# A change to a kernel

A Trainium2 kernel in Tile for eight cores. Each change is traced through the code before it is run; then its result is given, and at the end why.

## The inputs

From the reference program:

~~~python
kernel_name = 'mk_adaln_d2_jaxref_r8_f9ac0c'
~~~

The reference program's inputs, by name, type and shape, before any split over the cores:

~~~text
L0_attn_J: bfloat16 [4, 1024, 128]
L0_attn_W_Q: bfloat16 [128, 128]
L0_attn_W_K: bfloat16 [128, 128]
L0_attn_gamma: bfloat16 [128]
L0_attn_beta: bfloat16 [128]
L0_ffn_gate_w: bfloat16 [8, 128]
L0_ffn_gate_b: bfloat16 [8]
L0_ffn_w1: bfloat16 [8, 128, 512]
L0_ffn_b1: bfloat16 [8, 512]
L0_ffn_w2: bfloat16 [8, 512, 128]
L0_ffn_b2: bfloat16 [8, 128]
L0_c: bfloat16 [4, 128]
L0_wmod: bfloat16 [128, 768]
L1_attn_W_emb: bfloat16 [2048, 128]
L1_attn_W_anchor: bfloat16 [64, 64]
L1_attn_W_out: bfloat16 [128, 1024]
L1_attn_b_out: bfloat16 [128]
L1_ffn_w1_w: bfloat16 [512, 128]
L1_ffn_w1_s: bfloat16 [512]
L1_ffn_w2_w: bfloat16 [512, 128]
L1_ffn_w2_s: bfloat16 [512]
L1_ffn_h1_w: bfloat16 [512, 512]
L1_ffn_h1_s: bfloat16 [512]
L1_ffn_h2_w: bfloat16 [512, 512]
L1_ffn_h2_s: bfloat16 [512]
L1_ffn_w3_w: bfloat16 [128, 512]
L1_ffn_w3_s: bfloat16 [128]
L1_c: bfloat16 [4, 128]
L1_wmod: bfloat16 [128, 768]
~~~

## The kernel

This version passes the check below. Lines that stand in the diff are not repeated here, as marked.

~~~python
import math
from contextlib import ExitStack
import concourse.bass as bass
import concourse.tile as tile
from concourse import mybir
from concourse.libnrt import PhysicalAddress, get_dma_mask_from_physical, logical_to_physical_core_id
from concourse.masks import make_identity
F32 = mybir.dt.float32
BF16 = mybir.dt.bfloat16
ALU = mybir.AluOpType
ACTF = mybir.ActivationFunctionType
AX = mybir.AxisListType
EPS = 1e-5
GROUP = [list(range(8))]
DEL = 0.125
CST = 1.0 / (128.0 * DEL)
def input_shard_spec():
    ab = ("core_a", "core_b", "hbm")[:2]
    return {
        "L0_attn_J": (ab, None, None),
        "L0_c": (ab, None),
        "L1_c": (ab, None),
    }
def kernel(tc: tile.TileContext, ins: dict, outs: list) -> None:
    nc = tc.nc
    with ExitStack() as es:
        es.enter_context(nc.allow_low_precision("bf16 activations"))
        es.enter_context(nc.allow_non_contiguous_dma("small loads"))
        cp = es.enter_context(tc.tile_pool(name="const", bufs=1))
        wp = es.enter_context(tc.tile_pool(name="work", bufs=1))
        sp = es.enter_context(tc.tile_pool(name="small", bufs=2))
        rp = es.enter_context(tc.tile_pool(name="rot", bufs=3))
        front = ExitStack()
        pools = [front.enter_context(tc.tile_pool(name="psumf", bufs=1, space=bass.MemoryType.PSUM))]
        V, A, G, P = nc.vector, nc.scalar, nc.gpsimd, nc.tensor
        def pu():
            return pools[-1].tile([128, 1024], F32, name="pu", bufs=3)
        def py():
            return pools[-1].tile([128, 512], F32, name="py", bufs=8 if len(pools) == 1 else 2)
        def pyb():
            return pools[-1].tile([128, 1024], BF16, name="py", bufs=8 if len(pools) == 1 else 2)
        def sc_(a, b):
            return slice(a * b, a * b + b)
        J = ins["L0_attn_J"]
        crow = cp.tile([1, 2, 128], BF16, name="crow")
        wmod = [cp.tile([128, 768], BF16, name=f"wmod{l}") for l in range(2)]
        A.dma_start(out=crow[:, 0, :], in_=ins["L0_c"][:, :])
        A.dma_start(out=wmod[0][:], in_=ins["L0_wmod"][:, :])
        S_ = nc.sync
        half = S_.partition_id() % 2
        x0 = wp.tile([128, 8, 128], BF16, name="x0")
        for i in range(2):
            off = half * 512 if i == 0 else (1 - half) * 512
            S_.dma_start(out=x0[:, i * 4 : i * 4 + 4, :],
                         in_=J[0, bass.ds(off, 512), :].rearrange("(p t) d -> p t d", t=4))
        wq = cp.tile([128, 128], BF16, name="wq")
# ... lines 57 to 91 stand in the diff
        S_.dma_start(out=stageB[1:2, :], in_=row("L1_ffn_w3_s"))
        for i, k in enumerate(["w1_s", "w2_s", "h1_s", "h2_s"]):
            S_.dma_start(out=stageB[2 + 4 * i : 6 + 4 * i, :], in_=row("L1_ffn_" + k))
        fw = cp.tile([128, 2, 4, 128], BF16, name="fw")
        fh = cp.tile([128, 2, 4, 512], BF16, name="fh")
        fw3 = cp.tile([128, 512], BF16, name="fw3")
        for i, k in enumerate(["w1_w", "w2_w"]):
            S_.dma_start(out=fw[:, i, :, :], in_=ins["L1_ffn_" + k][:, :].rearrange("(c p) i -> p c i", p=128))
        for i, k in enumerate(["h1_w", "h2_w"]):
            S_.dma_start(out=fh[:, i, :, :], in_=ins["L1_ffn_" + k][:, :].rearrange("(c p) i -> p c i", p=128))
        S_.dma_start(out=fw3[:], in_=ins["L1_ffn_w3_w"][:, :])
        ones = cp.tile([128, 512], BF16, name="ones")
        V.memset(ones[:], 1.0)
        one11 = cp.tile([1, 1], BF16, name="one11")
        V.memset(one11[:], 1.0)
        warm = cp.tile([1, 1], F32, name="warm")
        A.activation(warm[:], one11[:], ACTF.Gelu)
        ident = cp.tile([128, 128], BF16, name="ident")
        make_identity(nc, ident[:])
        mhalf = cp.tile([128, 8], F32, name="mhalf")
# ... lines 112 to 127 stand in the diff
            for _ in range(n):
# ... lines 129 to 145 stand in the diff
                    P.matmul(cl[:, j : j + 1], lhsT=wmod[l][:, sc_(j, 128)], rhs=sc[:, s_ : s_ + 1],
# ... lines 147 to 172 stand in the diff
                self.st, self.mv, self.ve, self.rs, self.nb = (t_("st_", [T, 6]), t_("mv_", [T, 2]), t_("ve_", [T]),
# ... lines 174 to 189 stand in the diff
                V.tensor_scalar(out, self.src(t), self.mv[:, t, 0:1], self.rs[:, t : t + 1], ALU.subtract, ALU.mult)
# ... lines 191 to 211 stand in the diff
        A.copy(Mm[:], Mm_p[:, 0:128])
        Z_p = py()
# ... lines 214 to 241 stand in the diff
            P.transpose(hT_p[:, sc_(t, 128)], h0[:, t, :], ident[:])
# ... lines 243 to 285 stand in the diff
        gg0 = cp.tile([128, 128], F32, name="gg0")
        A.copy(gg0[:], rw_p[:, 0:128])
        gb0h = cp.tile([128, 128], BF16, name="gb0h")
        A.copy(gb0h[:], rw_p[:, 128:256])
        xf = py()
        P.matmul(xf[:], lhsT=ident[:], rhs=x0[:, 0:4, :].rearrange("p t d -> p (t d)"), start=True, stop=False)
        P.matmul(xf[:], lhsT=ones[:, 0:128], rhs=bt(dg0[:, 1, :], 4), start=False, stop=True)
        dga1 = cp.tile([128, 128], BF16, name="dga1")
        Wc0 = cp.tile([128, 1024], BF16, name="Wc0")
        Wc = cp.tile([128, 1024], BF16, name="Wc")
        woT = cp.tile([128, 8, 128], BF16, name="woT")
        U0 = cp.tile([128, 16, 128], BF16, name="U0")
        U = cp.tile([128, 16, 128], BF16, name="U")
        def prep_wab():
            wa_p = pyb()
            P.transpose(wa_p[0:64, 0:64], wanc[:], ident[0:64, 0:64])
            P.transpose(wa_p[64:128, 64:128], wanc[:], ident[0:64, 0:64])
            A.mul(wab[0:64, 0:64], wa_p[0:64, 0:64], 0.125)
            A.mul(wab[64:128, 64:128], wa_p[64:128, 64:128], 0.125)
        def prep_wc0(i):
            u = py()
            for k in range(4):
                P.matmul(u[:, sc_(k, 128)], lhsT=wemb[:, i * 4 + k, :], rhs=wab[:], start=True, stop=True)
            A.copy(Wc0[:, sc_(i, 512)], u[:])
        def prep_wc(i):
            u = py()
            P.matmul(u[:], lhsT=MTa1[:], rhs=Wc0[:, sc_(i, 512)], start=True, stop=True)
            A.copy(Wc[:, sc_(i, 512)], u[:])
        def prep_wo(i):
            u = py()
            for k in range(4):
                P.matmul(u[:, sc_(k, 128)], lhsT=wout[:, sc_(i * 4 + k, 128)], rhs=dga1[:], start=True, stop=True)
            A.copy(woT[:, sc_(i, 4), :].rearrange("p k o -> p (k o)"), u[:])
        def prep_u0(i, q):
            u = py()
            for k in range(4):
                h = i * 8 + k * 2 + q
                r = sc_(q, 64)
# ... lines 324 to 334 stand in the diff
        Lc = LN(4, "c", lambda t: x1[:, t, :])
        xn1 = wp.tile([128, 4, 128], BF16, name="xn1")
        h1T = wp.tile([128, 512], BF16, name="h1T")
        def center(t):
            V.scalar_tensor_tensor(an[:, t, :], in0=Lb.src(t), scalar=Lb.mv[:, t, 0:1], in1=gg0[:], op0=ALU.subtract,
                                   op1=ALU.mult)
# ... lines 341 to 393 stand in the diff
        gss = [None] * 8
# ... lines 395 to 411 stand in the diff
        top = sp.tile([128, 4, 8], F32, name="top")
        idx = sp.tile([128, 4, 8], mybir.dt.uint32, name="idx")
        for t in range(4):
            V.max(top[:, t, :], g[:, t, :])
        dd = sp.tile([128, 4], F32, name="dd")
        V.tensor_tensor(dd[:], top[:, :, 1], top[:, :, 0], ALU.subtract)
        ex = sp.tile([128, 4], F32, name="ex")
        G.tensor_tensor(ex[:], ebase[:], dd[:], ALU.pow)
        for e in range(2, 8):
            scale_w2(e)
        b2s = cp.tile([8, 128], BF16, name="b2s")
        V.tensor_tensor(b2s[:], b2[:], gb0h[0:8, :], ALU.mult)
        for t in range(4):
            V.max_index(idx[:, t, :], top[:, t, :], g[:, t, :])
        idf = sp.tile([128, 4, 8], F32, name="idf")
        V.tensor_copy(idf[:], idx[:])
        w01 = sp.tile([128, 4, 2], F32, name="w01")
        V.tensor_scalar(w01[:, :, 0], ex[:], 1.0, None, ALU.add)
        V.reciprocal(w01[:, :, 0], w01[:, :, 0])
        V.tensor_tensor(w01[:, :, 1], ex[:], w01[:, :, 0], ALU.mult)
        wt = wp.tile([128, 4, 8], F32, name="wt")
        wt2 = wp.tile([128, 4, 8], F32, name="wt2")
        for w_, j in ((wt, 0), (wt2, 1)):
            V.tensor_tensor(w_[:], iota8[:].unsqueeze(1).to_broadcast([128, 4, 8]),
                            idf[:, :, j : j + 1].to_broadcast([128, 4, 8]), ALU.is_equal)
            V.tensor_tensor(w_[:], w_[:], w01[:, :, j : j + 1].to_broadcast([128, 4, 8]), ALU.mult)
        V.tensor_tensor(wt[:], wt[:], wt2[:], ALU.add)
        wtb = wp.tile([128, 4, 8], BF16, name="wtb")
        V.tensor_copy(wtb[:], wt[:])
        x2 = wp.tile([128, 4, 128], F32, name="x2")
        Ld = LN(4, "d", lambda t: x2[:, t, :])
        def down_mm(e, y, ts):
            for t in ts:
                for c in range(4):
                    P.matmul(y[:, sc_(t, 128)], lhsT=gss[e][:, c, sc_(t, 128)], rhs=W2s[:, e * 4 + c, :],
                             start=(c == 0), stop=(c == 3))
        def down_acc(e, y, ts):
            for t in ts:
                V.scalar_tensor_tensor(x2[:, t, :], in0=y[:, sc_(t, 128)], scalar=wt[:, t, e : e + 1],
                                       in1=(x1 if e == 0 else x2)[:, t, :], op0=ALU.mult, op1=ALU.add)
        dgs = cp.tile([128, 17, 128], BF16, name="dgs")
        fwT = cp.tile([128, 2, 512], BF16, name="fwT")
        fhT = cp.tile([128, 2, 4, 512], BF16, name="fhT")
        fw3T = cp.tile([128, 4, 128], BF16, name="fw3T")
        bob = cp.tile([128, 128], BF16, name="bob")
        def prep_dgs():
            p = pyb()
            P.transpose(p[:, 0:18], stageB[:], ident[0:18, 0:18])
            colB = cp.tile([128, 19], F32, name="colB")
            V.tensor_copy(colB[:, 0:18], p[:, 0:18])
            V.tensor_tensor(colB[:, 18:19], colB[:, 1:2], g1[:, 1:2], ALU.mult)
            for i in range(17):
                G.tensor_scalar(dgs[:, i, :], ident[:], colB[:, 2 + i : 3 + i], None, ALU.mult)
            G.tensor_copy(bob[:], colB[:, 0:1].to_broadcast([128, 128]))
        def prep_fw():
            u = pu()
            for i in range(2):
                for c in range(4):
                    P.matmul(u[:, i * 512 + c * 128 : i * 512 + (c + 1) * 128], lhsT=fw[:, i, c, :],
                             rhs=dgs[:, i * 4 + c, :], start=True, stop=True)
            A.copy(fwT[:].rearrange("p a b -> p (a b)"), u[:])
        def prep_fh(l, i2):
            u = pu()
            for i in range(2):
                for c in range(4):
                    P.matmul(u[:, i * 512 + c * 128 : i * 512 + (c + 1) * 128], lhsT=fh[:, l, c, sc_(i2 * 2 + i, 128)],
                             rhs=dgs[:, 8 + l * 4 + c, :], start=True, stop=True)
            A.copy(fhT[:, l, i2 * 2 : i2 * 2 + 2, :].rearrange("p a b -> p (a b)"), u[:])
        def prep_fw3():
            u = pu()
            for i in range(4):
                P.matmul(u[:, sc_(i, 128)], lhsT=fw3[:, sc_(i, 128)], rhs=dgs[:, 16, :], start=True, stop=True)
            A.copy(fw3T[:].rearrange("p a b -> p (a b)"), u[:, 0:512])
        for e in range(7):
            y = py()
            down_mm(e, y, range(4))
            if e < 6:
                ups(e + 2)
            down_acc(e, y, range(4))
            if e == 0:
                wT_p = pyb()
                for t in range(4):
                    P.transpose(wT_p[0:8, sc_(t, 128)], wtb[:, t, :], ident[:])
                wT = wp.tile([8, 512], BF16, name="wT")
                V.tensor_copy(wT[:], wT_p[0:8, 0:512])
            if e == 1:
                bp = py()
                for t in range(4):
                    P.matmul(bp[:, sc_(t, 128)], lhsT=wT[:, sc_(t, 128)], rhs=b2s[:], start=True, stop=True)
                V.tensor_tensor(x2[:], x2[:], bp[:].rearrange("p (t d) -> p t d", t=4), ALU.add)
# ... lines 502 to 516 stand in the diff
        h2T = wp.tile([128, 4, 128], BF16, name="h2T")
# ... lines 518 to 524 stand in the diff
                P.transpose(p[:, sc_(t, 128)], h2[:, t, :], ident[:])
            A.copy(h2T[:, 2 * i : 2 * i + 2, :].rearrange("p a b -> p (a b)"), p[:, i * 256 : i * 256 + 256])
        Ls, nms, Es = [None] * 4, [None] * 4, [None] * 4
        def lg_mm(t):
            L = pu()
            Ls[t] = L
            for q in range(2):
                P.matmul(L[:, sc_(q, 512)], lhsT=h2T[:, t, :], rhs=Wc[:, sc_(q, 512)], start=True, stop=True)
        def lg_max(t):
# ... lines 534 to 546 stand in the diff
            A.activation(E[:].rearrange("p h a -> p (h a)"), Ls[t][:], ACTF.Exp)
        def norm(t):
            E = Es[t]
            z1 = sp.tile([128, 16, 32], BF16, name="z1")
            V.tensor_tensor(z1[:], E[:, :, 0:32], E[:, :, 32:64], ALU.add)
            Z = sp.tile([128, 16], F32, name="Z", bufs=4)
            V.tensor_reduce(Z[:], z1[:], AX.X, ALU.add)
            R = sp.tile([128, 16], F32, name="R", bufs=4)
            V.reciprocal(R[:], Z[:])
            (V if t == 3 else G).tensor_tensor(attn[:, t, :].rearrange("p (h a) -> p h a", a=64), E[:],
                                               R[:].unsqueeze(2).to_broadcast([128, 16, 64]), ALU.mult)
        def accum(t):
            for q in range(2):
                P.matmul(TT[:, sc_(q, 512)], lhsT=h2[:, t, :], rhs=attn[:, t, sc_(q, 512)], start=(t == 0), stop=(t == 3))
        def atrans(t):
            p = pyb()
            for k in range(8):
                P.transpose(p[:, sc_(k, 128)], attn[:, t, sc_(k, 128)], ident[:])
            A.copy(aT[:, t, :, :].rearrange("p k n -> p (k n)"), p[:])
        shape_h2(0)
        lg_mm(0)
        shape_h2(1)
# ... lines 569 to 582 stand in the diff
        TT = pu()
        accum(0)
        atrans(0)
        norm(2)
        accum(1)
        atrans(1)
        norm(3)
        accum(2)
        accum(3)
        order.close()
        order.enter_context(tc.manual_schedule(engines={ET.PE, ET.Activation, ET.DVE}))
        mineF = wp.tile([128, 512], F32, name="mineF")
        mine = mineF[:].bitcast(BF16)
        theirsF = wp.tile([128, 512], F32, name="theirsF")
        theirs = theirsF[:].bitcast(BF16)
        A.copy(mine[:, 0:512], TT[:, 0:512])
        V.tensor_copy(mine[:, 512:1024], TT[:, 512:1024])
        with tc.collective(replica_groups=GROUP, alternate_barrier_sems=True, shared_outs=[theirsF[:]], sems=1) as cc:
            for arm in tc.SwitchCoreId([mybir.EngineType.Pool], n=128):
                peer = PhysicalAddress.from_phys(logical_to_physical_core_id(arm.logical ^ 1, arm.node_id_4),
                                                 node_id=arm.node_id_4)
                cc.remote_dma(theirsF[:], mineF[:], remote_sem=cc.sems[0], pid=peer.pnc, routing_id=peer.rid,
                              dma_engine_mask=0xFFFF)
            cc.wait_inc(cc.sems[0], 16, acquire=[theirsF[:]])
        P_p = pu()
        S_p = py()
        def anchors(s_, src):
            for k in range(8):
                P.matmul(S_p[:, k : k + 1], lhsT=src[:, sc_(k, 128)], rhs=cst_c[:], start=(s_ == 0 and k == 0),
                         stop=(s_ == 1 and k == 7), skip_group_check=True)
            for k in range(8):
                for j in range(2):
                    P.matmul(P_p[64 * j : 64 * j + 64, sc_(k, 128)], lhsT=src[:, sc_(2 * k + j, 64)], rhs=U[:, 2 * k + j, :],
                             start=(s_ == 0 and k % 4 == 0), stop=(s_ == 1 and k % 4 == 3), skip_group_check=True)
# ... lines 617 to 633 stand in the diff
        h3T = wp.tile([128, 512], BF16, name="h3T")
        Le = LN(4, "e", lambda t: x3[:, t, :])
        for i in range(2):
            yp = py()
            for t in (2 * i, 2 * i + 1):
                P.matmul(yp[:, sc_(t, 128)], lhsT=bob[:], rhs=dga1[:], start=True, stop=False)
                for k in range(8):
# ... lines 641 to 647 stand in the diff
        f2 = wp.tile([128, 2, 4, 256], BF16, name="f2")
        f3 = wp.tile([128, 2, 4, 256], BF16, name="f3")
        fl = lambda ap: ap.rearrange("p c n -> p (c n)")
        sgs = [None, None]
        def ffn_norm(i):
            p = pyb()
            for t in (2 * i, 2 * i + 1):
                Le.plain(xn3[:, t, :], t)
                P.transpose(p[:, sc_(t, 128)], xn3[:, t, :], ident[:])
# ... lines 657 to 664 stand in the diff
            for c in range(4):
                P.matmul(b_p[:, sc_(c, 256)], lhsT=fwT[:, 1, sc_(c, 128)], rhs=h3T[:, sc_(i, 256)], start=True, stop=True)
            s_ = sp.tile([128, 1024], BF16, name="s_")
            A.activation(s_[:], a_p[:], ACTF.Silu)
# ... lines 669 to 681 stand in the diff
        outv = outs[0].rearrange("b n d -> (b n d)").rearrange("(r p f) -> p r f", r=8, p=128)
        def ffn_out(i, cc):
            o_p = py()
            for t in range(2):
                for c in range(4):
# ... lines 687 to 707 stand in the diff
        ffn_gate(0)
        ffn_in(1)
        ffn_gate(1)
        ffn_h(0, 0, f1, f2)
        ffn_h(1, 0, f1, f2)
        ffn_h(0, 1, f2, f3)
        ffn_h(1, 1, f2, f3)
        with tc.collective(replica_groups=GROUP, alternate_barrier_sems=True, shared_outs=[every[:]], sems=2) as cc:
            ffn_out(0, cc)
            ffn_out(1, cc)
        order.close()
~~~

## The check

Each version is built for the chip and then run in the instruction-level simulator with its race detector on. The run must end, and the outputs must be finite and agree with the reference within bounds. A version can fail by a data race, a semaphore race, a deadlock, NaN or inf, wrong values, a read of memory that it has not written, or a refusal by the build. The simulator fills memory that was never written with NaN and refuses most reads of bytes that still belong to an earlier tile. Tile gives a tile its slot at its first write; tiles of one tag take their slots in the order in which the code first writes them, while other ready work may be reordered; a deadlock over slots is found when the kernel is built.

## Change 1, to the kernel above

~~~diff
--- before.py
+++ after.py
@@ -57,35 +57,34 @@
         wk = cp.tile([128, 128], BF16, name="wk")
         S_.dma_start(out=wq[:], in_=ins["L0_attn_W_Q"][:, :])
         S_.dma_start(out=wk[:], in_=ins["L0_attn_W_K"][:, :])
-        b1r = cp.tile([1, 4096], BF16, name="b1r")
-        S_.dma_start(out=b1r[:], in_=ins["L0_ffn_b1"][:, :].rearrange("e h -> (e h)").rearrange("(o n) -> o n", o=1))
-        W1 = cp.tile([128, 8, 512], BF16, name="W1")
-        def load_w1(e):
-            S_.dma_start(out=W1[:, e : e + 4, :], in_=ins["L0_ffn_w1"][e : e + 4, :, :].rearrange("e d h -> d e h"))
-        load_w1(0)
-        stageA = cp.tile([10, 128], BF16, name="stageA")
+        stageA = cp.tile([42, 128], BF16, name="stageA")
         stageB = cp.tile([18, 128], BF16, name="stageB")
         row = lambda k: ins[k][:].rearrange("(c p) -> c p", p=128)
         S_.dma_start(out=stageA[0:1, :], in_=row("L0_attn_gamma"))
         S_.dma_start(out=stageA[1:2, :], in_=row("L0_attn_beta"))
+        S_.dma_start(out=crow[:, 1, :], in_=ins["L1_c"][:, :])
         S_.dma_start(out=stageA[2:10, :], in_=ins["L0_ffn_gate_w"][:, :])
-        load_w1(4)
-        S_.dma_start(out=crow[:, 1, :], in_=ins["L1_c"][:, :])
-        gbr = cp.tile([1, 8], BF16, name="gbr")
-        S_.dma_start(out=gbr[:], in_=ins["L0_ffn_gate_b"][:].rearrange("(o d) -> o d", o=1))
+        S_.dma_start(out=stageA[10:42, :], in_=ins["L0_ffn_b1"][:, :].rearrange("e (c p) -> (e c) p", p=128))
+        S_.dma_start(out=wmod[1][:], in_=ins["L1_wmod"][:, :])
         wanc = cp.tile([64, 64], BF16, name="wanc")
         S_.dma_start(out=wanc[:], in_=ins["L1_attn_W_anchor"][:, :])
-        S_.dma_start(out=wmod[1][:], in_=ins["L1_wmod"][:, :])
         wout = cp.tile([128, 1024], BF16, name="wout")
         S_.dma_start(out=wout[:], in_=ins["L1_attn_W_out"][:, :])
+        W1 = cp.tile([128, 8, 512], BF16, name="W1")
+        def load_w1(e):
+            S_.dma_start(out=W1[:, e : e + 4, :], in_=ins["L0_ffn_w1"][e : e + 4, :, :].rearrange("e d h -> d e h"))
         wemb = cp.tile([128, 16, 128], BF16, name="wemb")
         wembr = ins["L1_attn_W_emb"][:, :].rearrange("(k p) c -> p k c", p=128)
         S_.dma_start(out=wemb[:, 0:8, :], in_=wembr[:, 0:8, :])
+        load_w1(0)
         S_.dma_start(out=wemb[:, 8:16, :], in_=wembr[:, 8:16, :])
+        gbr = cp.tile([1, 8], BF16, name="gbr")
+        S_.dma_start(out=gbr[:], in_=ins["L0_ffn_gate_b"][:].rearrange("(o d) -> o d", o=1))
+        load_w1(4)
         W2 = cp.tile([128, 8, 4, 128], BF16, name="W2")
         for e in range(0, 8, 4):
-            S_.dma_start(out=W2[:, e : e + 4, :, :].rearrange("p e c d -> p e (c d)"),
-                         in_=ins["L0_ffn_w2"][e : e + 4, :, :].rearrange("e (p c) d -> p e (c d)", c=4))
+            S_.dma_start(out=W2[:, e : e + 4, :, :].rearrange("p e c d -> p (e c) d"),
+                         in_=ins["L0_ffn_w2"][e : e + 4, :, :].rearrange("e (c p) d -> p (e c) d", p=128))
         b2 = cp.tile([8, 128], BF16, name="b2")
         S_.dma_start(out=b2[:], in_=ins["L0_ffn_b2"][:, :])
         S_.dma_start(out=stageB[0:1, :], in_=row("L1_attn_b_out"))
@@ -112,16 +111,14 @@
         G.memset(mhalf[:], -0.5)
         ebase = cp.tile([128, 4], F32, name="ebase")
         G.memset(ebase[:], math.e)
-        cst_r = cp.tile([1, 128], BF16, name="cst_r")
-        V.memset(cst_r[:], CST)
         cst_c = cp.tile([128, 1], BF16, name="cst_c")
         V.memset(cst_c[:], CST)
         wab = cp.tile([128, 128], BF16, name="wab")
-        V.memset(wab[:], 0.0)
+        G.memset(wab[:], 0.0)
         iota8 = cp.tile([128, 8], F32, name="iota8")
         G.iota(iota8[:], pattern=[[1, 8]], base=0, channel_multiplier=0, allow_small_or_imprecise_dtypes=True)
         sel = cp.tile([16, 16, 64], BF16, name="sel")
-        V.memset(sel[:], 1.0)
+        G.memset(sel[:], 1.0)
         G.affine_select(out=sel[:], in_=sel[:], pattern=[[1, 16], [0, 64]], compare_op=ALU.is_equal, fill=0.0,
                         base=0, channel_multiplier=-1)
         def heat(ap, n):
@@ -129,17 +126,23 @@
                 P.matmul(ap, lhsT=ones[:, 0:128], rhs=ones[:], start=True, stop=True)
         def bt(ap, n):
             return ap.unsqueeze(1).to_broadcast([128, n, 128])
+        def run(*lists):
+            lists = [list(l) for l in lists]
+            while any(lists):
+                for l in lists:
+                    if l:
+                        l.pop(0)()
         def mods_pe(l):
             cl = py()
             P.matmul(cl[:, 6:7], lhsT=crow[:, l, :], rhs=one11[:], start=True, stop=True)
             th = sp.tile([128, 1], F32, name="th")
             A.activation(th[:], cl[:, 6:7], ACTF.Tanh, scale=0.5)
             scf = sp.tile([128, 1], F32, name="scf")
-            V.scalar_tensor_tensor(scf[:], in0=th[:], scalar=1.0, in1=cl[:, 6:7], op0=ALU.add, op1=ALU.mult)
             sc = sp.tile([128, 2], BF16, name="sc")
-            V.tensor_copy(sc[:, 0:1], scf[:])
-            V.tensor_tensor(sc[:, 1:2], scf[:], sc[:, 0:1], ALU.subtract)
-            return cl, sc
+            ops = [lambda: V.scalar_tensor_tensor(scf[:], in0=th[:], scalar=1.0, in1=cl[:, 6:7], op0=ALU.add, op1=ALU.mult),
+                   lambda: V.tensor_copy(sc[:, 0:1], scf[:]),
+                   lambda: V.tensor_tensor(sc[:, 1:2], scf[:], sc[:, 0:1], ALU.subtract)]
+            return cl, sc, ops
         def mods_mm(l, cl, sc):
             for j in range(6):
                 for s_ in range(2):
@@ -147,26 +150,25 @@
                              start=(s_ == 0), stop=(s_ == 1))
         def mods_cols(l, cl):
             mc = cp.tile([128, 6], F32, name=f"mc{l}")
-            V.tensor_scalar(mc[:], cl[:, 0:6], 0.5, None, ALU.mult)
             D = cp.tile([128, 2], F32, name=f"D{l}")
-            V.tensor_scalar(D[:], mc[:, 1::3], 1.0, None, ALU.add)
-            o = cp.tile([128, 2], F32, name=f"o{l}")
-            V.scalar_tensor_tensor(o[:], in0=D[:], scalar=-DEL, in1=mc[:, 0::3], op0=ALU.mult, op1=ALU.add)
-            V.tensor_scalar(o[:], o[:], CST, None, ALU.mult)
-            return mc, D, o
-        def shiftT(D, o, j, name):
-            m = cp.tile([128, 128], BF16, name=name)
-            V.tensor_scalar(m[:], ident[:], D[:, j : j + 1], o[:, j : j + 1], ALU.mult, ALU.add)
-            return m
+            o = cp.tile([128, 1], F32, name=f"o{l}")
+            m = cp.tile([128, 128], BF16, name=f"MTa{l}")
+            ops = [lambda: V.tensor_scalar(mc[:], cl[:, 0:6], 0.5, None, ALU.mult),
+                   lambda: V.tensor_scalar(D[:], mc[:, 1::3], 1.0, None, ALU.add),
+                   lambda: V.scalar_tensor_tensor(o[:], in0=D[:, 0:1], scalar=-DEL, in1=mc[:, 0:1], op0=ALU.mult,
+                                                  op1=ALU.add),
+                   lambda: V.tensor_scalar(o[:], o[:], CST, None, ALU.mult),
+                   lambda: V.tensor_scalar(m[:], ident[:], D[:, 0:1], o[:], ALU.mult, ALU.add)]
+            return mc, D, m, ops
         def clampg(mc, l):
             src = mc[:, 2::3]
             sg = sp.tile([128, 2], F32, name="sg")
-            V.tensor_scalar(sg[:], src, 0.0, 2.0, ALU.is_ge, ALU.mult)
-            V.tensor_scalar(sg[:], sg[:], -1.0, None, ALU.add)
             g = cp.tile([128, 2], F32, name=f"g{l}")
-            V.tensor_tensor(g[:], src, sg[:], ALU.mult)
-            V.scalar_tensor_tensor(g[:], in0=g[:], scalar=0.25, in1=sg[:], op0=ALU.max, op1=ALU.mult)
-            return g
+            ops = [lambda: V.tensor_scalar(sg[:], src, 0.0, 2.0, ALU.is_ge, ALU.mult),
+                   lambda: V.tensor_scalar(sg[:], sg[:], -1.0, None, ALU.add),
+                   lambda: V.tensor_tensor(g[:], src, sg[:], ALU.mult),
+                   lambda: V.scalar_tensor_tensor(g[:], in0=g[:], scalar=0.25, in1=sg[:], op0=ALU.max, op1=ALU.mult)]
+            return g, ops
         class LN:
             def __init__(self, T, name, src):
                 t_ = lambda n, w: sp.tile([128] + w, F32, name=n + name, bufs=1)
@@ -174,16 +176,16 @@
                                                                t_("rs_", [T]), t_("nb_", [T]))
                 self.src = src
             def stats(self, a, b):
-                for t in range(a, b):
-                    V.bn_stats(self.st[:, t, :], self.src(t))
-                for t in range(a, b):
-                    V.bn_aggr(self.mv[:, t, :], self.st[:, t, :])
-                V.tensor_scalar(self.ve[:, a:b], self.mv[:, a:b, 1], EPS, None, ALU.add)
-                G.tensor_tensor(self.rs[:, a:b], self.ve[:, a:b], mhalf[:, 0 : b - a], ALU.pow)
+                bn = lambda t: lambda: V.bn_stats(self.st[:, t, :], self.src(t))
+                ag = lambda t: lambda: V.bn_aggr(self.mv[:, t, :], self.st[:, t, :])
+                def fin():
+                    V.tensor_scalar(self.ve[:, a:b], self.mv[:, a:b, 1], EPS, None, ALU.add)
+                    G.tensor_tensor(self.rs[:, a:b], self.ve[:, a:b], mhalf[:, 0 : b - a], ALU.pow)
+                return [bn(t) for t in range(a, b)] + [ag(t) for t in range(a, b)] + [fin]
             def shift(self, a, b):
-                V.scalar_tensor_tensor(self.nb[:, a:b], in0=self.mv[:, a:b, 0], scalar=-1.0, in1=self.rs[:, a:b],
-                                       op0=ALU.mult, op1=ALU.mult)
-                V.tensor_scalar(self.nb[:, a:b], self.nb[:, a:b], DEL, None, ALU.add)
+                return [lambda: V.scalar_tensor_tensor(self.nb[:, a:b], in0=self.mv[:, a:b, 0], scalar=-1.0,
+                                                       in1=self.rs[:, a:b], op0=ALU.mult, op1=ALU.mult),
+                        lambda: V.tensor_scalar(self.nb[:, a:b], self.nb[:, a:b], DEL, None, ALU.add)]
             def shifted(self, out, t):
                 V.tensor_scalar(out, self.src(t), self.rs[:, t : t + 1], self.nb[:, t : t + 1], ALU.mult, ALU.add)
             def plain(self, out, t):
@@ -191,21 +193,17 @@
         ET = mybir.EngineType
         order = ExitStack()
         order.enter_context(tc.manual_schedule(engines={ET.PE, ET.Activation, ET.DVE, ET.Pool}))
-        hp = py()
-        heat(hp[:], 4)
-        cl0, sc0 = mods_pe(0)
-        heat(hp[:], 3)
+        cl0, sc0, ops = mods_pe(0)
         mods_mm(0, cl0, sc0)
         L0 = LN(8, "a", lambda t: x0[:, t, :])
-        L0.stats(0, 2)
-        mc0, D0, o0 = mods_cols(0, cl0)
-        MTa0 = shiftT(D0, o0, 0, "MTa0")
         BT_p = py()
         P.matmul(BT_p[:, 0:128], lhsT=wk[:], rhs=wq[:], start=True, stop=True)
         BT = wp.tile([128, 128], BF16, name="BT")
         A.copy(BT[:], BT_p[:, 0:128])
-        L0.stats(2, 4)
-        MTb0 = shiftT(D0, o0, 1, "MTb0")
+        run(ops, L0.stats(0, 2))
+        mc0, D0, MTa0, ops = mods_cols(0, cl0)
+        g0, ops2 = clampg(mc0, 0)
+        run(L0.stats(2, 4), ops)
         Mm_p = pyb()
         P.transpose(Mm_p[:, 0:128], MTa0[:], ident[:])
         Mm = wp.tile([128, 128], BF16, name="Mm")
@@ -214,28 +212,14 @@
         P.matmul(Z_p[:, 0:128], lhsT=BT[:], rhs=MTa0[:], start=True, stop=True)
         Z2 = wp.tile([128, 128], BF16, name="Z2")
         A.copy(Z2[:], Z_p[:, 0:128])
-        heat(hp[:], 4)
         X_p = py()
         P.matmul(X_p[:, 0:128], lhsT=MTa0[:], rhs=Z2[:], start=True, stop=True)
         X = wp.tile([128, 128], BF16, name="X")
         A.mul(X[:], X_p[:, 0:128], 1.0 / math.sqrt(128.0))
         h0 = wp.tile([128, 8, 128], BF16, name="h0")
-        L0.stats(4, 6)
-        L0.shift(0, 2)
-        for t in range(2):
-            L0.shifted(h0[:, t, :], t)
-        L0.stats(6, 8)
-        L0.shift(2, 4)
-        for t in range(2, 4):
-            L0.shifted(h0[:, t, :], t)
-        g0 = clampg(mc0, 0)
-        W1p = cp.tile([128, 8, 4, 128], BF16, name="W1p")
-        def prep_w1(e):
-            u = py()
-            P.matmul(u[:], lhsT=MTb0[:], rhs=W1[:, e, :], start=True, stop=False)
-            P.matmul(u[:], lhsT=cst_r[:], rhs=b1r[:, sc_(e, 512)], start=False, stop=True)
-            A.copy(W1p[:, e, :, :].rearrange("d c p -> d p c"), u[:].rearrange("d (p c) -> d p c", c=4))
-        prep_w1(0)
+        hs = lambda a, b: [lambda t=t: L0.shifted(h0[:, t, :], t) for t in range(a, b)]
+        run(L0.stats(4, 6), L0.shift(0, 2) + hs(0, 2))
+        run(L0.stats(6, 8), L0.shift(2, 4) + hs(2, 4))
         hT_p = pyb()
         G_p = py()
         for t in range(4):
@@ -243,43 +227,45 @@
             P.matmul(G_p[:, 0:128], lhsT=h0[:, t, :], rhs=h0[:, t, :], start=(t == 0), stop=False)
         h0T = wp.tile([128, 512], BF16, name="h0T")
         A.copy(h0T[:], hT_p[:, 0:512])
-        L0.shift(4, 6)
+        run(L0.shift(4, 6) + hs(4, 6), ops2)
+        cl1, sc1, ops = mods_pe(1)
+        run(L0.shift(6, 8) + hs(6, 8), ops)
         for t in range(4, 6):
-            L0.shifted(h0[:, t, :], t)
-        L0.shift(6, 8)
-        L0.shifted(h0[:, 6, :], 6)
-        A.activation(h0[:, 7, :], x0[:, 7, :], ACTF.Identity, scale=L0.rs[:, 7:8], bias=L0.nb[:, 7:8])
-        prep_w1(1)
+            P.matmul(G_p[:, 0:128], lhsT=h0[:, t, :], rhs=h0[:, t, :], start=False, stop=False)
         HX_p = py()
         P.matmul(HX_p[:], lhsT=X[:], rhs=h0T[:], start=True, stop=True)
         HXT = wp.tile([128, 512], BF16, name="HXT")
         A.copy(HXT[:], HX_p[:])
+        stT_p = pyb()
+        P.transpose(stT_p[:, 0:42], stageA[:], ident[0:42, 0:42])
+        cols = cp.tile([128, 42], F32, name="cols")
+        A.copy(cols[:], stT_p[:, 0:42])
+        gwT = cp.tile([128, 8], BF16, name="gwT")
+        A.copy(gwT[:], stT_p[:, 2:10])
+        for t in range(6, 8):
+            P.matmul(G_p[:, 0:128], lhsT=h0[:, t, :], rhs=h0[:, t, :], start=False, stop=(t == 7))
         Jn = py()
         for t in range(4):
             P.matmul(Jn[:, sc_(t, 128)], lhsT=h0T[:, sc_(t, 128)], rhs=Mm[:], start=(t == 0), stop=False,
                      skip_group_check=True)
-        for t in range(4, 8):
-            P.matmul(G_p[:, 0:128], lhsT=h0[:, t, :], rhs=h0[:, t, :], start=False, stop=(t == 7))
-        stT_p = pyb()
-        P.transpose(stT_p[:, 0:10], stageA[:], ident[0:10, 0:10])
-        cols = cp.tile([128, 10], F32, name="cols")
-        A.copy(cols[:], stT_p[:, 0:10])
         Gs = wp.tile([128, 128], BF16, name="Gs")
         V.tensor_copy(Gs[:], G_p[:, 0:128])
         GM_p = py()
         P.matmul(GM_p[:, 0:128], lhsT=Gs[:], rhs=Mm[:], start=True, stop=True)
+        mods_mm(1, cl1, sc1)
         gc = sp.tile([128, 2], F32, name="gc")
         V.tensor_scalar(gc[:], cols[:, 0:2], g0[:, 0:1], None, ALU.mult)
         dg0 = cp.tile([128, 3, 128], BF16, name="dg0")
-        V.tensor_scalar(dg0[:, 0, :], ident[:], gc[:, 0:1], None, ALU.mult)
+        V.tensor_scalar(dg0[:, 2, :], ident[:], g0[:, 1:2], None, ALU.mult)
         GM = wp.tile([128, 128], BF16, name="GM")
         V.tensor_copy(GM[:], GM_p[:, 0:128])
-        prep_w1(2)
         for t in range(4):
             P.matmul(Jn[:, sc_(t, 128)], lhsT=HXT[:, sc_(t, 128)], rhs=GM[:], start=False, stop=(t == 3),
                      skip_group_check=True)
+        V.tensor_scalar(dg0[:, 0, :], ident[:], gc[:, 0:1], None, ALU.mult)
         V.tensor_scalar(dg0[:, 1, :], ident[:], gc[:, 1:2], None, ALU.mult)
-        V.tensor_scalar(dg0[:, 2, :], ident[:], g0[:, 1:2], None, ALU.mult)
+        mc1, D1, MTa1, ops = mods_cols(1, cl1)
+        ops.pop(0)()
         rw_p = py()
         P.matmul(rw_p[:, 0:128], lhsT=ones[:, 0:128], rhs=dg0[:, 0, :], start=True, stop=True)
         P.matmul(rw_p[:, 128:256], lhsT=ones[:, 0:128], rhs=dg0[:, 2, :], start=True, stop=True)
@@ -324,11 +310,9 @@
                 P.matmul(u[:, sc_(k, 128)], lhsT=wemb[r, 8 + h // 2, :], rhs=woT[r, h // 2, :], start=True, stop=True)
             A.copy(U0[:, i * 8 + q : i * 8 + q + 7 : 2, :], u[:].rearrange("p (k o) -> p k o", k=4))
         def prep_u(i):
-            u = pu()
-            for k in range(2):
-                P.matmul(u[:, sc_(k, 512)], lhsT=MTa1[:], rhs=U0[:, sc_(i * 2 + k, 4), :].rearrange("p k o -> p (k o)"),
-                         start=True, stop=True)
-            V.tensor_copy(U[:, sc_(i, 8), :].rearrange("p k o -> p (k o)"), u[:])
+            u = py()
+            P.matmul(u[:], lhsT=MTa1[:], rhs=U0[:, sc_(i, 4), :].rearrange("p k o -> p (k o)"), start=True, stop=True)
+            V.tensor_copy(U[:, sc_(i, 4), :].rearrange("p k o -> p (k o)"), u[:])
         Lb = LN(4, "b", lambda t: Jn[:, sc_(t, 128)])
         an = wp.tile([128, 4, 128], F32, name="an")
         x1 = wp.tile([128, 4, 128], F32, name="x1")
@@ -341,53 +325,33 @@
         def resid(t):
             V.scalar_tensor_tensor(x1[:, t, :], in0=an[:, t, :], scalar=Lb.rs[:, t : t + 1], in1=xf[:, sc_(t, 128)],
                                    op0=ALU.mult, op1=ALU.add)
-        prep_w1(3)
-        Lb.stats(0, 2)
-        cl1, sc1 = mods_pe(1)
-        Lb.stats(2, 4)
-        prep_w1(4)
-        mods_mm(1, cl1, sc1)
+        prep_wab()
+        g1, ops2 = clampg(mc1, 1)
+        run(Lb.stats(0, 2), ops)
+        run(Lb.stats(2, 4), ops2)
+        prep_wc0(0)
+        prep_wc0(1)
         center(0)
         center(1)
         resid(0)
         resid(1)
-        prep_w1(5)
-        Lc.stats(0, 2)
-        mc1, D1, o1 = mods_cols(1, cl1)
-        center(2)
-        center(3)
-        resid(2)
-        resid(3)
-        Lc.stats(2, 4)
-        g1 = clampg(mc1, 1)
         V.tensor_scalar(dga1[:], ident[:], g1[:, 0:1], None, ALU.mult)
-        MTa1 = shiftT(D1, o1, 0, "MTa1")
-        prep_w1(6)
-        prep_w1(7)
-        prep_wab()
-        gwT = cp.tile([128, 8], BF16, name="gwT")
-        A.copy(gwT[:], cols[:, 2:10])
-        gwp_p = py()
-        P.matmul(gwp_p[:, 0:8], lhsT=MTb0[:], rhs=gwT[:], start=True, stop=False)
-        P.matmul(gwp_p[:, 0:8], lhsT=cst_r[:], rhs=gbr[:], start=False, stop=True)
-        gwp = cp.tile([128, 8], BF16, name="gwp")
-        A.copy(gwp[:], gwp_p[:, 0:8])
         prep_wo(0)
         prep_wo(1)
-        prep_wc0(0)
-        prep_wc0(1)
+        cr = lambda a, b: [lambda t=t: center(t) for t in range(a, b)] + [lambda t=t: resid(t) for t in range(a, b)]
+        run(Lc.stats(0, 2), cr(2, 4))
+        run(Lc.stats(2, 4))
+        prep_u0(0, 0)
+        prep_u0(0, 1)
+        prep_wc(0)
+        prep_wc(1)
         for i in range(2):
             p = pyb()
             for t in (2 * i, 2 * i + 1):
                 Lc.plain(xn1[:, t, :], t)
                 P.transpose(p[:, sc_(t % 2, 128)], xn1[:, t, :], ident[:])
-            V.tensor_scalar(h1T[:, sc_(i, 256)], p[:, 0:256], DEL, None, ALU.add)
-        for i in range(2):
-            prep_wc(i)
-            for q in range(2):
-                prep_u0(i, q)
-        front.close()
-        pools.append(es.enter_context(tc.tile_pool(name="psum", bufs=1, space=bass.MemoryType.PSUM)))
+            V.tensor_scalar(h1T[:, sc_(i, 256)], p[:, 0:256], D0[:, 1:2], mc0[:, 3:4], ALU.mult, ALU.add)
+            prep_u0(1, i)
         W2s = cp.tile([128, 32, 128], BF16, name="W2s")
         def scale_w2(e):
             G.tensor_tensor(W2s[:, sc_(e, 4), :], W2[:, e, :, :], bt(gb0h[:], 4), ALU.mult)
@@ -395,17 +359,17 @@
         def ups(e):
             gs = rp.tile([128, 4, 512], BF16, name="gs")
             gss[e] = gs
-            for c2 in range(2):
-                u = pu()
-                for k in range(2):
-                    P.matmul(u[:, sc_(k, 512)], lhsT=W1p[:, e, c2 * 2 + k, :], rhs=h1T[:], start=True, stop=True)
-                A.activation(gs[:, c2 * 2 : c2 * 2 + 2, :].rearrange("p a b -> p (a b)"), u[:], ACTF.Gelu)
+            for c in range(4):
+                u = py()
+                P.matmul(u[:], lhsT=W1[:, e, sc_(c, 128)], rhs=h1T[:], start=True, stop=True)
+                A.activation(gs[:, c, :], u[:], ACTF.Gelu, bias=cols[:, 10 + e * 4 + c : 11 + e * 4 + c])
         ups(0)
         scale_w2(0)
         scale_w2(1)
         g_p = py()
         for t in range(4):
-            P.matmul(g_p[:, sc_(t, 8)], lhsT=h1T[:, sc_(t, 128)], rhs=gwp[:], start=True, stop=True)
+            P.matmul(g_p[:, sc_(t, 8)], lhsT=h1T[:, sc_(t, 128)], rhs=gwT[:], start=True, stop=False)
+            P.matmul(g_p[:, sc_(t, 8)], lhsT=ones[0:1, 0:128], rhs=gbr[:], start=False, stop=True)
         ups(1)
         g = sp.tile([128, 4, 8], F32, name="g")
         V.tensor_copy(g[:], g_p[:, 0:32].rearrange("p (t e) -> p t e", t=4))
@@ -502,15 +466,18 @@
             if e == 2:
                 prep_dgs()
             if e in (3, 4):
-                prep_u(e - 3)
+                prep_u(2 * e - 6)
+                prep_u(2 * e - 5)
         A.activation(warm[:], one11[:], ACTF.Exp)
         ya, yb = py(), py()
         down_mm(7, ya, (0, 1))
         down_mm(7, yb, (2, 3))
         down_acc(7, ya, (0, 1))
-        Ld.stats(0, 2)
+        run(Ld.stats(0, 2))
         down_acc(7, yb, (2, 3))
-        Ld.stats(2, 4)
+        run(Ld.stats(2, 4))
+        front.close()
+        pools.append(es.enter_context(tc.tile_pool(name="psum", bufs=1, space=bass.MemoryType.PSUM)))
         prep_fw()
         prep_fh(0, 0)
         h2 = wp.tile([128, 4, 128], BF16, name="h2")
@@ -518,7 +485,7 @@
         attn = wp.tile([128, 4, 1024], BF16, name="attn")
         aT = wp.tile([128, 4, 8, 128], BF16, name="aT")
         def shape_h2(i):
-            Ld.shift(2 * i, 2 * i + 2)
+            run(Ld.shift(2 * i, 2 * i + 2))
             p = pyb()
             for t in (2 * i, 2 * i + 1):
                 Ld.shifted(h2[:, t, :], t)
@@ -534,13 +501,16 @@
             nm = sp.tile([128, 16], BF16, name="nm", bufs=4)
             nms[t] = nm
             V.tensor_reduce(nm[:], Ls[t][:].rearrange("p (h a) -> p h a", a=64), AX.X, ALU.max, negate=True)
-        def lg_exp(t):
+        nmTs = [None] * 4
+        def lg_tr(t):
             p = pyb()
             P.transpose(p[0:16, 0:128], nms[t][:], ident[:])
-            nmT = sp.tile([16, 128], BF16, name="nmT")
+            nmT = sp.tile([16, 128], BF16, name="nmT", bufs=4)
+            nmTs[t] = nmT
             A.copy(nmT[:], p[0:16, 0:128])
+        def lg_exp(t):
             for q in range(2):
-                P.matmul(Ls[t][:, sc_(q, 512)], lhsT=nmT[:], rhs=sel[:, sc_(q, 8), :].rearrange("p h a -> p (h a)"),
+                P.matmul(Ls[t][:, sc_(q, 512)], lhsT=nmTs[t][:], rhs=sel[:, sc_(q, 8), :].rearrange("p h a -> p (h a)"),
                          start=False, stop=True, skip_group_check=True)
             E = sp.tile([128, 16, 64], BF16, name="E", bufs=4)
             Es[t] = E
@@ -569,14 +539,18 @@
         lg_max(0)
         lg_mm(1)
         lg_mm(2)
+        lg_tr(0)
+        lg_max(1)
+        lg_tr(1)
         lg_exp(0)
-        lg_max(1)
+        lg_max(2)
+        lg_tr(2)
         lg_exp(1)
-        lg_max(2)
+        norm(0)
         lg_mm(3)
+        lg_max(3)
         lg_exp(2)
-        norm(0)
-        lg_max(3)
+        lg_tr(3)
         lg_exp(3)
         norm(1)
         prep_fw3()
@@ -617,17 +591,17 @@
         atrans(2)
         anchors(0, mine)
         atrans(3)
-        prep_fh(0, 1)
         anchors(1, theirs)
         S = wp.tile([128, 8], F32, name="S")
         V.tensor_scalar(S[:], S_p[:, 0:8], 1e-30, None, ALU.max)
         Ri = wp.tile([128, 8], F32, name="Ri")
         V.reciprocal(Ri[:], S[:])
         Pm = wp.tile([128, 8, 128], BF16, name="Pm")
-        V.tensor_tensor(Pm[:, 0:4, :], P_p[:, 0:512].rearrange("p (k o) -> p k o", k=4),
-                        Ri[:, 0:4].unsqueeze(2).to_broadcast([128, 4, 128]), ALU.mult)
-        for k in range(4, 8):
+        V.tensor_tensor(Pm[:, 0:5, :], P_p[:, 0:640].rearrange("p (k o) -> p k o", k=5),
+                        Ri[:, 0:5].unsqueeze(2).to_broadcast([128, 5, 128]), ALU.mult)
+        for k in range(5, 8):
             A.mul(Pm[:, k, :], P_p[:, sc_(k, 128)], Ri[:, k : k + 1])
+        prep_fh(0, 1)
         prep_fh(1, 0)
         x3 = wp.tile([128, 4, 128], F32, name="x3")
         xn3 = wp.tile([128, 4, 128], BF16, name="xn3")
@@ -641,7 +615,7 @@
                     P.matmul(yp[:, sc_(t, 128)], lhsT=aT[:, t, k, :], rhs=Pm[:, k, :], start=False, stop=(k == 7))
             V.tensor_tensor(x3[:, 2 * i : 2 * i + 2, :], x2[:, 2 * i : 2 * i + 2, :],
                             yp[:, sc_(i, 256)].rearrange("p (t d) -> p t d", t=2), ALU.add)
-            Le.stats(2 * i, 2 * i + 2)
+            run(Le.stats(2 * i, 2 * i + 2))
         prep_fh(1, 1)
         A.activation(warm[:], one11[:], ACTF.Silu)
         f1 = wp.tile([128, 2, 4, 256], BF16, name="f1")
@@ -657,8 +631,6 @@
             V.tensor_scalar(h3T[:, sc_(i, 256)], p[:, sc_(i, 256)], D1[:, 1:2], mc1[:, 3:4], ALU.mult, ALU.add)
         def ffn_in(i):
             a_p = pu()
-            if i == 0:
-                heat(a_p[:, 0:512], 3)
             for c in range(4):
                 P.matmul(a_p[:, sc_(c, 256)], lhsT=fwT[:, 0, sc_(c, 128)], rhs=h3T[:, sc_(i, 256)], start=True, stop=True)
             b_p = pu()
@@ -669,13 +641,15 @@
             sgs[i] = (b_p, s_)
         def ffn_gate(i):
             b_p, s_ = sgs[i]
-            V.tensor_tensor(fl(f1[:, i, :, :]), b_p[:], s_[:], ALU.mult)
+            for q in range(2):
+                V.tensor_tensor(fl(f1[:, i, 2 * q : 2 * q + 2, :]), b_p[:, sc_(q, 512)], s_[:, sc_(q, 512)], ALU.mult)
         def ffn_h(i, l, src, dst):
             u = pu()
-            for c in range(4):
-                for k in range(4):
-                    P.matmul(u[:, sc_(c, 256)], lhsT=fhT[:, l, k, sc_(c, 128)], rhs=src[:, i, k, :], start=(k == 0),
-                             stop=(k == 3))
+            for kk in range(2):
+                for c in range(4):
+                    for k in (2 * kk, 2 * kk + 1):
+                        P.matmul(u[:, sc_(c, 256)], lhsT=fhT[:, l, k, sc_(c, 128)], rhs=src[:, i, k, :],
+                                 start=(k == 0 and c % 2 == 0), stop=(k == 3 and c % 2 == 1), skip_group_check=True)
             A.activation(fl(dst[:, i, :, :]), u[:], ACTF.Gelu)
         x4 = wp.tile([128, 2, 256], BF16, name="x4")
         every = W1
@@ -687,21 +661,21 @@
                     P.matmul(o_p[:, sc_(t, 128)], lhsT=f3[:, i, c, sc_(t, 128)], rhs=fw3T[:, c, :], start=(c == 0),
                              stop=(c == 3))
             V.tensor_tensor(x4[:, i, :], x3[:, 2 * i : 2 * i + 2, :].rearrange("p t d -> p (t d)"), o_p[:, 0:256], ALU.add)
-            nc.sync.dma_start(out=outv[:, 0, sc_(i, 256)], in_=x4[:, i, :])
-            for arm in tc.SwitchCoreId([mybir.EngineType.Pool], n=128):
+            for arm in tc.SwitchCoreId([ET.Pool, ET.SP], n=128):
                 rank = arm.logical % 8
                 root = arm.logical - rank
                 phys = [logical_to_physical_core_id(root + r, arm.node_id_4) for r in range(8)]
+                masks = [get_dma_mask_from_physical(phys[r], phys[0]) for r in range(8)]
                 if rank:
                     dst = PhysicalAddress.from_phys(phys[0], node_id=arm.node_id_4)
                     cc.remote_dma(every[:, rank, sc_(i, 256)], x4[:, i, :], remote_sem=cc.sems[i], pid=dst.pnc,
-                                  routing_id=dst.rid, dma_engine_mask=get_dma_mask_from_physical(phys[rank], phys[0]))
+                                  routing_id=dst.rid, dma_engine_mask=masks[rank])
                 else:
                     if i == 0:
                         cc.wait_entry_barrier(synchronizes=[])
-                    inc = sum(bin(get_dma_mask_from_physical(phys[r], phys[0])).count("1") for r in range(1, 8))
-                    cc.wait_inc(cc.sems[i], inc, acquire=[every[:, :, sc_(i, 256)]])
-            nc.sync.dma_start(out=outv[:, 1:8, sc_(i, 256)], in_=every[:, 1:8, sc_(i, 256)])
+                    cc.wait_inc(cc.sems[i], sum(bin(m).count("1") for m in masks[1:]), acquire=[every[:, :, sc_(i, 256)]])
+                    nc.sync.dma_start(out=outv[:, 0, sc_(i, 256)], in_=x4[:, i, :])
+                    nc.sync.dma_start(out=outv[:, 1:8, sc_(i, 256)], in_=every[:, 1:8, sc_(i, 256)])
         ffn_norm(0)
         ffn_in(0)
         ffn_norm(1)
~~~

### Trace

1. The hunks in order.
- Loads: `b1r` is dropped. `stageA` grows from 10 to 42 rows, with b1 in rows 10 to 41. `crow[:, 1, :]`, `wmod[1]`, `W1` and `gbr` move. `W2` is loaded as `(c p)` instead of `(p c)`.
- Constants: `cst_r` is dropped; the memsets of `wab` and `sel` go to Pool.
- Helpers: `run` is new. `mods_pe`, `mods_cols`, `clampg`, `LN.stats` and `LN.shift` now return lists of closures instead of issuing.
- Front sequence: the `hp` heats and `prep_w1` are dropped; the order of mods, stats, `h0` and `G_p` changes; `cols` becomes [128, 42].
- `prep_u` uses one `py` tile; the middle section is reordered; `h1T` is scaled and shifted from `D0` and `mc0`.
- `ups` uses `py` tiles and a bias from `cols`; the gate uses `gwT` and `gbr` directly.
- The expert loop runs before `front.close()`, which moves after `Ld.stats`.
- `lg_exp` is split into `lg_tr` and `lg_exp`; `Pm` splits at 5; `prep_fh(0, 1)` moves.
- `ffn_gate` is halved; `ffn_h` gets new loops and flags; the output DMAs move under the root arm on SP.

2. Loads. `ups` takes `W1[:, e, sc_(c, 128)]`, so row p of chunk c is h = c·128 + p. `W2` as `(c p)` puts that same h at `[p, e, c, :]`. b1 as `(e c) p` in rows 10 + 4e + c becomes column 10 + 4e + c after the transpose; for e = 7, c = 3 that is 41, the last of 42. The three layouts agree.

3. `run` pops one closure from each list in turn and calls it. A closure therefore emits its Vector instruction only when `run` (or `ops.pop(0)()`) reaches it. For every helper that now returns a list, the question is whether some reader is emitted before the `run`.

4. `mods_pe(0)`. Emitted at the call: `P.matmul(cl[:, 6:7], ...)` and `A.activation(th[:], ...)`. The tiles `scf` and `sc` are only declared. The writes of `sc` sit in the list: `lambda: V.tensor_copy(sc[:, 0:1], scf[:])` and `lambda: V.tensor_tensor(sc[:, 1:2], ...)`. At return nothing has written `sc0`.

The next lines are `cl0, sc0, ops = mods_pe(0)` and then `mods_mm(0, cl0, sc0)`. Is `mods_mm` deferred too? Its body is a plain `for j in range(6): for s_ in range(2):` around `P.matmul(cl[:, j : j + 1], lhsT=wmod[l][:, sc_(j, 128)], rhs=sc[:, s_ : s_ + 1], ...)`, with no lambda. All 12 matmuls are emitted there. First trip, j = 0, s_ = 0, reads `sc0[:, 0:1]`; a middle trip, j = 3, s_ = 0, reads it again; the last, j = 5, s_ = 1, reads `sc0[:, 1:2]`.

The list is first run at `run(ops, L0.stats(0, 2))`, after the `BT_p` matmul and `A.copy(BT[:], ...)`. So each read of `sc0` precedes its only writes in program order. Dependencies are recorded from accesses as they are traced, so no read-after-write edge from the later copy to these matmuls can arise; the later write would instead be ordered behind the reads. A tile gets its slot at its first write, and `sc0` has had none when the matmul reads it. Could an earlier tile of tag `sc` supply bytes? `mods_pe(0)` makes the first one. The rhs is therefore memory never written. This is a failure on every schedule.

5. The other deferred helpers.
- `mods_pe(1)`: `run(L0.shift(6, 8) + hs(6, 8), ops)` stands before `mods_mm(1, cl1, sc1)`, so this one is ordered correctly. That contrast confirms that only the layer 0 call is out of order.
- `mods_cols(0, cl0)`: `run(L0.stats(2, 4), ops)` emits the five operations, and then `P.transpose(Mm_p..., MTa0[:], ...)` reads.
- `clampg(mc0, 0)`: `ops2` runs with `L0.shift(4, 6)`, before `gc` reads `g0`.
- `mods_cols(1)`: one operation is popped, the other four run with `Lb.stats(0, 2)`; `MTa1` is first read in `prep_wc(0)`, later.
- `clampg(mc1, 1)`: `ops2` runs with `Lb.stats(2, 4)`; `dga1` reads `g1` later.
- `L0.stats(4, 6)` beside `L0.shift(0, 2) + hs(0, 2)`: the shift needs `rs` for 0 to 1, written by `fin` of the earlier `run`.
- `cr(2, 4)` beside `Lc.stats(0, 2)`: the stats read `x1` for 0 and 1, written by `resid(0)` and `resid(1)` before.

6. Front PSUM slots: 8 `py` tiles of 2 KiB fill 16 KiB, and no `pu()` is written before the moved `front.close()`, since `prep_u` and `ups` now use `py()`. Long holders are `Jn` (to `center(3)`) and `xf` (to `resid(3)`). Does PE reach a write that needs their slots ahead of something DVE needs for those operations? `center` and `resid` need `gg0`, `Jn`, `xf` and statistics, all produced earlier. No cycle over slots appears.

7. Later pool: L0 to L2 take three `pu` slots, and `lg_mm(3)` comes after `lg_exp(0)` has been issued, which frees the first. `lg_tr` uses `py` with 2 slots, each released by its `A.copy`. `nmT` has bufs=4, enough for four `nmTs`.

8. `ffn_h`: columns c = 0 and 1 share a 2 KiB bank, 2 and 3 the next. `start=(k == 0 and c % 2 == 0)` clears the bank's bits once; c = 1 at k = 0 finds them clear and overwrites, and later k add. The Trainium skill (PSUM) gives exactly this idiom: `first_mm` only on the first matmul in the bank, with the groups in disjoint columns. It holds.

9. `h1T` is `p·D0[:, 1:2] + mc0[:, 3:4]`; `mc[:, 1::3]` is columns 1 and 4, so `D0[:, 1]` is 1 + mc4 with shift mc3, both fp32 [128, 1]. The gate bias matmul `ones[0:1, 0:128]` by `gbr` is a K = 1 product, legal. The Gelu bias is an SBUF fp32 [128, 1] column, written by `A.copy(cols[:], ...)` before `ups(0)`.

10. Output: in the root arm `wait_inc` on `cc.sems[i]` comes before the SP copies of `every`. Whether another rank's output is looked at cannot be told from the printed lines; it is not needed for the verdict.

11. Ranking. The certain fault is step 4: `mods_mm(0, cl0, sc0)` reads `sc0` ahead of the closures that write it. It comes near the start of the kernel, before any doubt about the output DMAs. It is expected to show as a read of memory never written; a build that trips over a tile with no slot, or NaN flowing on from `cl0`, would be a less likely form of the same fault. Forecast: failure by a read of unwritten memory.

Verdict before the run: it reads memory that it has not written, or goes out of bounds (chance of passing: 3 in 100).

### Result

The version read memory that it had not written, or went out of bounds.

~~~text
concourse.bass_interp.WorkerFailure: Worker process crashed during simulation: 1 (exit code 1), 2 (exit code 1), 3 (exit code 1), 4 (exit code 1), 5 (exit code 1), 6 (exit code 1), 7 (exit code 1), 8 (exit code 1)
Worker 1 raised RuntimeError: Attempt to read data for sbuf tensor sc_193 (id: 36) accessed memory that's uninitialized
(The other workers' errors are in this exception's `raised`, and on stderr.)
~~~

## Trying a fix

Step 4 of the trace found this fault. The message's tensor `sc_193` is the tile named `sc`, here `sc0`; "uninitialized" is its read as `rhs` by `mods_mm(0, cl0, sc0)`, emitted before `run(ops, L0.stats(0, 2))`. The reader must move behind that run.

~~~diff
--- before.py
+++ after.py
@@ -195,5 +195,4 @@
         order.enter_context(tc.manual_schedule(engines={ET.PE, ET.Activation, ET.DVE, ET.Pool}))
         cl0, sc0, ops = mods_pe(0)
-        mods_mm(0, cl0, sc0)
         L0 = LN(8, "a", lambda t: x0[:, t, :])
         BT_p = py()
@@ -202,4 +201,5 @@
         A.copy(BT[:], BT_p[:, 0:128])
         run(ops, L0.stats(0, 2))
+        mods_mm(0, cl0, sc0)
         mc0, D0, MTa0, ops = mods_cols(0, cl0)
         g0, ops2 = clampg(mc0, 0)
~~~

Both columns of `sc0` are now written before the 12 matmuls are traced, and `mods_cols` still reads `cl0` after them. The move adds no tile; `cl0` merely stays open across the `BT_p` product, in another of the eight front slots. The deferred layer 1 helpers are already ordered. The remaining risk is a fault hidden behind this early one, chiefly in the output arms, where only the root now writes `outs`. Chance of passing: 84 in 100.

The patched version passed the check.

The run confirms that, with `mods_mm(0, cl0, sc0)` below the run of its closures, no other fault is found by this check; the patched version was not run on a chip. The patch cures the fault. It gives up the place of the 12 matmuls ahead of the `BT_p` product. A plain `run(ops)` before `mods_mm` would be another mend, at the cost of interleaving with `L0.stats(0, 2)`. No hunk was tested alone.

## Why change 1 failed

The rule, from the code and from how Tile records dependencies: in straight code like this, a read gets a read-after-write edge only from writes traced before it. Before the change, `mods_pe` issued its own `V.tensor_copy` and `V.tensor_tensor` into `sc` before it returned, so any call of `mods_mm` on the result came after both writes.

On hardware, which was not tried, the values would be wrong: the Trainium skill's architecture page says engines synchronise only through semaphores, and here none makes the matmuls wait for `sc0`, so they would take whatever bytes lie there.

The trace in hindsight. The forecast before the first run was right. Step 4 decided it.

One false wording, step 1: `mods_pe` and the others "now return lists of closures instead of issuing". `mods_pe` still issues one `P.matmul` and one `A.activation` at the call; step 4 states this correctly.

The result settles step 11's open alternatives: the kernel built, and the simulator refused the read before any NaN was reported. The pass of the patched version shows that the places checked in steps 5 to 9 hide no fault that this check finds. Step 10 left the other ranks' output open; the patched version keeps those lines and passes.

To carry over. When a helper is changed from issuing instructions to returning closures, check for each call that the closures which write a tile are run before the first reader of that tile is emitted. The reader may be issued directly, as `mods_mm` reads `sc` here, or may itself come from a closure.
